# Criss-cross attention with residual over square feature maps

A Trainium2 kernel in raw Bass, and a series of changes to it. Each change is traced through the code, then its result is given.

For each batch the kernel projects x to q, k and v, scores every pixel against its row and its column, takes one joint softmax over both, and adds the scaled attended v to x. The asserts and the view of a PSUM bank as `CT` tiles of 128 fix C at 512 and H and W at 96, so `SCAN` and `PAIRS` are 24 and `GROUPS` is 192. Every engine runs a prologue that projects batch 0 and then a `Fori` loop, whose `batch` body interleaves the attention of batch b with the projection items of batch b + 1 and a scan of the magnitudes of a later batch through two `x_next` slots. That scan sets power-of-two scales for the fp16 high and low parts, and a matmul of `ident_bf` with `diag_bf` adds `MASKED` to the diagonal of the column scores. Cumulative semaphore counts, with initial increments for slots that start free, order the engines.

## The inputs

The reference program's inputs, by name, type and shape:

~~~text
x: float32 [8, 512, 96, 96]
L0_conv_Wq: float32 [64, 512]
L0_conv_bq: float32 [64]
L0_conv_Wk: float32 [64, 512]
L0_conv_bk: float32 [64]
L0_conv_Wv: float32 [512, 512]
L0_conv_bv: float32 [512]
L0_conv_gamma: float32 [1]
~~~

## The kernel

This version passes the check below. Parts that the changes do not touch are left out, as marked.

~~~python
from contextlib import ExitStack
import concourse.bass as bass
from concourse import mybir
F32 = mybir.dt.float32
F16 = mybir.dt.float16
BF16 = mybir.dt.bfloat16
I32 = mybir.dt.int32
ALU = mybir.AluOpType
ACT = mybir.ActivationFunctionType
AX_X = mybir.AxisListType.X
RMAX = bass.bass_isa.ReduceOp.max
P = 128
EXPONENT = 0x7F800000
TOP = 2.0 ** 14
TINY = 2.0 ** -40
MASKED = -1e30
ROW, COL = 0, 1
def criss_cross_attention(nc, x, wqkT, wvT, bqk, bv, gamma, out):
    B, C, H, W = x.shape
    L = H
    assert H == W and C % P == 0 and L <= P
    HW = H * W
    CT = C // P
    CQ = wqkT.shape[1] // 2
    assert 2 * CQ == P
    BLK = 256
    PT = BLK // P
    NB = HW // BLK
    assert BLK % P == 0 and NB % 2 == 0
    SUBS = PT + 1
    ITEMS = NB * SUBS
    G = 4
    NG = L // G
    NP = NG // 2
    PAIRS = 2 * NP
    TT = 2
    TP = CT // TT
    HALF = 2 * NG * TT
    GROUPS = TP * HALF
    VU = 6
    LOADS = GROUPS // TT
    assert LOADS % VU == 0 and CT % TT == 0
    CH = 2 * G * W
    NCH = HW // CH
    SCW = 1536
    SCAN = HW * CT // SCW
    NXT = 2
    AHEAD = 2
    OUTS = 3
    V_OUT = 3
    QK_PIECES = 8
    HEAD = 20
    STATS = 6
    TURN = 10
    S_ITEMS = HEAD + NP + STATS
    T_ITEMS = ITEMS - S_ITEMS
    DEAL = (T_ITEMS - TURN) // 2
    assert T_ITEMS == 2 * DEAL + TURN
    RES_LAG = 2
    STORE_LAG = 14
    PROLOGUE_LAG = 4
    PROLOGUE_SCAN = 4 + 3 * (SCAN - 1) + PROLOGUE_LAG
    assert PROLOGUE_SCAN + 10 < ITEMS
    x_blk = x.rearrange("b (t c) h w -> b c t (h w)", c=P)
    x_acc = x.rearrange("b (t c) h w -> b t c (h w)", c=P)
    x_scan = x.rearrange("b (p k) h w -> b p (k h w)", p=P)
    out_acc = out.rearrange("b (t c) h w -> b t c (h w)", c=P)
    vT = nc.dram_tensor("v_pixel_major", [B, HW, CT * 2 * P], F16, kind="Internal").ap()
# ... lines 69 to 72 left out
    qk = nc.dram_tensor("qk_halves", [B, 2, P, HW], F16, kind="Internal").ap()
    qk_store = qk.rearrange("b a p n -> b p a n")
    base = [(nc.sbuf_base + 63) // 64 * 64]
    def place(name, shape, dt, at=None):
        size = 1
        for n in shape[1:]:
            size *= n
        size *= 2 if dt in (BF16, F16) else 4
        where = base[0] if at is None else at
        t = nc.alloc_sbuf_tensor_at(name, shape, dt, offset=where)
        if at is None:
            step = 64 if size >= 64 else 32
            base[0] += (size + step - 1) // step * step
        return t, where
# ... lines 87 to 107 left out
    FIRST = 6
# ... lines 109 to 114 left out
    x_raw = [place(f"x_raw{s}", [P, CT, BLK], F32)[0] for s in range(2)]
    x_hi = [place(f"x_hi{s}", [P, CT, BLK], F16)[0] for s in range(2)]
    x_lo = [place(f"x_lo{s}", [P, CT, BLK], F16)[0] for s in range(2)]
    v_out = [place(f"v_out{k}", [P, CT, 2, P], F16)[0] for k in range(V_OUT)]
    qk_f32, _ = place("qk_f32", [P, BLK], F32)
    qk_pair = [place(f"qk_pair{s}", [P, 2, BLK], F16)[0] for s in range(2)]
    v_in = [place(f"v_in{u}", [L, G, TT, 2, P], F16)[0] for u in range(VU)]
    nmax, factor = {}, {}
    for o in (ROW, COL):
        nmax[o], at = place(f"nmax{o}", [L, L], F32)
        factor[o], _ = place(f"factor{o}", [L, L], F32, at=at)
    esum = {o: place(f"esum{o}", [L, L], F32)[0] for o in (ROW, COL)}
    ident, _ = place("ident", [L, L], F32)
# ... lines 128 to 144 left out
    S_FACTOR, O_FACTOR, SCALE_QK, SCALE_V, SCALE_X, BIAS_QK, EVAC_QK, EVAC_V = range(8)
# ... lines 146 to 150 left out
    with ExitStack() as ctx:
        pair = [ctx.enter_context(nc.psum_tensor(f"banks{2 * k}{2 * k + 1}", [P, 2, 512], F32)) for k in range(4)]
        bank = [pair[k // 2][:, k % 2, :] for k in range(8)]
        def sem(name):
            return ctx.enter_context(nc.semaphore(name))
# ... lines 156 to 162 left out
        w_hi_ready = sem("w_hi_ready")
        weights_split = sem("weights_split")
        waits_carried = sem("waits_carried")
        x_first_loaded = [sem(f"x_first_loaded{k}") for k in range(FIRST)]
        x_first_seen = sem("x_first_seen")
        x_next_loaded = [sem(f"x_next_loaded{s}") for s in range(NXT)]
        x_next_seen = [sem(f"x_next_seen{s}") for s in range(NXT)]
        xmax_own_ready = sem("xmax_own_ready")
        xmax_ready = sem("xmax_ready")
        scale_chain = sem("scale_chain")
        att_saved = sem("att_saved")
        proj_ready = sem("proj_ready")
        att_ready = sem("att_ready")
# ... lines 176 to 204 left out
        p_ready = sem("p_ready")
        v_loaded = [sem(f"v_loaded{u}") for u in range(VU)]
        o_mm = sem("o_mm")
        col_act = sem("col_act")
        col_dve = sem("col_dve")
        row_added = sem("row_added")
        res_added = [[sem(f"res_added{tt}_{c}") for c in range(NCH)] for tt in range(TT)]
        out_stored = [[sem(f"out_stored{tt}_{c}") for c in range(NCH)] for tt in range(TT)]
        QK_MM0, V_READY0, QK_READY0, SPLIT0, E0, P0, ONE0 = 2, 2, 2, 2, 2, 2, 1
        CHAIN = 7
        LINKS = 5
        ROUNDS = {"v": NB * PT // V_OUT, "x": NB // 2, "load": LOADS // VU}
        strip_bank = [bank[k][0:L, 0:G * L].rearrange("p (g l) -> p g l", g=G) for k in range(8)]
        pair_strips = [pair[2 + w][0:L, :, 0:G * L].rearrange("p u (g l) -> p u g l", g=G) for w in range(2)]
        out_bank = [bank[3 + k][:, 0:G * L].rearrange("p (g l) -> p g l", g=G) for k in range(OUTS)]
        T_BANK = 6
        stat = [bank[3][0:L, k * P:k * P + L] for k in range(3)]
        def strips_of(a):
            return {
                ROW: a[:, :].rearrange("c (h w) -> c h w", w=W),
                COL: a[:, :].rearrange("c (h w) -> c w h", w=W),
            }
        q_strips, k_hi_strips, k_lo_strips = strips_of(q_both), strips_of(k_hi), strips_of(k_lo)
        acc_strips = [strips_of(a) for a in acc]
        def wait_alone(eng, semaphore, value):
            eng.wait_ge(semaphore, value)
            eng.sem_inc(waits_carried, 1)
        def group_at(i):
            return i // HALF, (COL, ROW)[i // (NG * TT) % 2], i // TT % NG, i % TT
        def row_number(g):
            return g // HALF * (HALF // 2) + g % HALF - HALF // 2
        def col_number(g):
            return g // HALF * NG + g % HALF // TT
        def strips_at(j):
            return (COL, ROW)[j // NG], j % NG
        def pair_at(p):
            return (ROW, p) if p < NP else (COL, p - NP)
        def scan_at_pair(p):
            return range(p * SCAN // PAIRS, (p + 1) * SCAN // PAIRS)
        def groups_after(k, items):
            if not items:
                return range(k, k + 1)
            if k < DEAL:
                return range(k * HALF // DEAL, (k + 1) * HALF // DEAL)
            k -= DEAL + TURN
            return range(HALF + k * HALF // DEAL, HALF + (k + 1) * HALF // DEAL) if k >= 0 else range(0)
        block = ctx.enter_context(nc.Block())
        @block.sync
        def _(sp):
# ... lines 254 to 257 left out
            for tt in range(TT):
                for c in range(NCH):
                    sp.sem_inc(out_stored[tt][c], 16)
            sp.dma_start(wqk_raw[:, :, :], wqkT.rearrange("(t c) o -> c t o", c=P)).then_inc(weights_loaded, 16)
            sp.dma_start(wv_raw[:, :, :], wvT.rearrange("(t c) o -> c t o", c=P)).then_inc(weights_loaded, 16)
            sp.dma_start(bqk_col[:, :], bqk.rearrange("(c u) -> c u", u=1)).then_inc(weights_loaded, 16)
            with nc.allow_non_contiguous_dma(reason="a few columns of constants"):
                sp.dma_start(bv_col[:, :], bv.rearrange("(t c) -> c t", c=P)).then_inc(weights_loaded, 16)
                sp.dma_start(gamma_col[:, :], gamma.rearrange("(a u) -> a u", u=1).broadcast_to([P, 1])).then_inc(
                    weights_loaded, 16
                )
            def load_next(batch, scan, c):
                sp.wait_ge(x_next_seen[c % NXT], scan * (SCAN // NXT) + c // NXT + 1)
                for w in range(0, SCW, SCW // 2):
                    sp.dma_start(
                        x_next[c % NXT][:, w:w + SCW // 2], x_scan[batch, :, c * SCW + w:c * SCW + w + SCW // 2]
                    ).then_inc(x_next_loaded[c % NXT], 16)
            def load_qk(b):
                for s in range(2):
                    wait_alone(sp, qk_stored[s], (b + 1) * (ROUNDS["x"] * 16) + 16)
                for tt in range(TT):
                    for c in range(NCH):
                        wait_alone(sp, out_stored[tt][c], b * (TP * 16) + 16)
                for piece in range(QK_PIECES):
                    c = piece * 2 // QK_PIECES
                    px = slice(piece * HW // QK_PIECES, (piece + 1) * HW // QK_PIECES)
                    sp.dma_start(q_both[0:CQ, px], qk[b, 0, 0:CQ, px]).then_inc(qk_loaded[c], 16)
                    sp.dma_start(q_both[CQ:P, px], qk[b, 1, 0:CQ, px]).then_inc(qk_loaded[c], 16)
                    sp.dma_start(k_hi[0:CQ, px], qk[b, 0, CQ:P, px]).then_inc(qk_loaded[c], 16)
                    sp.dma_start(k_hi[CQ:P, px], qk[b, 0, CQ:P, px]).then_inc(qk_loaded[c], 16)
                    sp.dma_start(k_lo[0:CQ, px], qk[b, 1, CQ:P, px]).then_inc(qk_loaded[c], 16)
                    sp.dma_start(k_lo[CQ:P, px], qk[b, 1, CQ:P, px]).then_inc(qk_loaded[c], 16)
            def load_v(b, n):
                tp, o, h, _ = group_at(n * TT)
                u = n % VU
                if n >= VU:
                    sp.wait_ge(o_mm, b * GROUPS + (n - VU + 1) * TT + ONE0)
                sp.dma_start(
                    v_in[u][:, :, :, :, :].rearrange("p s y a c -> p s (y a c)"),
                    vT_load[o][b, tp, :, h * G:(h + 1) * G, :],
                ).then_inc(v_loaded[u], 16)
            def store_chunk(b, g):
                tp, o, h, tt = group_at(g)
                px = slice(h // 2 * CH, (h // 2 + 1) * CH)
                sp.wait_ge(res_added[tt][h // 2], b * (TP * 16) + tp * 16 + 16)
                sp.dma_start(out_acc[b, tp * TT + tt, :, px], acc[tt][:, px]).then_inc(out_stored[tt][h // 2], 16)
            def batch(b, items):
                load_qk(b)
                if items:
                    for c in range(NXT):
                        load_next((b + 2) % B, b + 1, c)
                for t in range(V_OUT):
                    wait_alone(sp, v_stored[t], (b + 1) * (ROUNDS["v"] * 16) + 16)
                wait_alone(sp, o_mm, b * GROUPS + ONE0)
                for n in range(VU):
                    load_v(b, n)
                for p in range(PAIRS):
                    if items:
                        for c in scan_at_pair(p):
                            if c + NXT < SCAN:
                                load_next((b + 2) % B, b + 1, c + NXT)
                for g in range(GROUPS):
                    tp, o, h, tt = group_at(g)
                    if tt and g // TT + VU < LOADS:
                        load_v(b, g // TT + VU)
                    if g % HALF >= STORE_LAG:
                        tp, o, h, tt = group_at(g - STORE_LAG)
                        if o == ROW and h % 2:
                            store_chunk(b, g - STORE_LAG)
                    if g % HALF == HALF - 1:
                        for last in range(g - STORE_LAG + 1, g + 1):
                            if group_at(last)[2] % 2:
                                store_chunk(b, last)
            with sp.Fori(0, SCAN // FIRST) as i:
                for k in range(FIRST):
                    sp.wait_ge(x_first_seen, i * FIRST + k + 1)
                    sp.dma_start(
                        x_first[k][:, :], x_scan[0, :, bass.ds((i * FIRST + k) * SCW, SCW)]
                    ).then_inc(x_first_loaded[k], 16)
            for c in range(SCAN):
# ... lines 338 to 341 left out
            for tt in range(TT):
                for c in range(NCH):
                    sp.wait_ge(out_stored[tt][c], B * (TP * 16) + 16)
        @block.gpsimd
        def _(pool):
            pool.sem_inc(qk_ready, QK_READY0)
            nc.gpsimd.memset(ident[:, :], 0.0).then_inc(ident_zero, 1)
            nc.gpsimd.memset(diag_bf[:, :, :], 0.0).then_inc(ident_zero, 1)
            pool.wait_ge(ident_zero, 2)
            nc.gpsimd.affine_select(
                out=ident[:, :], in_=ident[:, :], compare_op=ALU.not_equal, fill=1.0, base=0,
                pattern=[[-1, L]], channel_multiplier=1,
            ).then_inc(consts_set, 1)
# ... lines 355 to 357 left out
            ).then_inc(consts_set, 1)
            pool.wait_ge(consts_set, 2)
            nc.gpsimd.tensor_copy(ident_bf[:, :], ident[:, :]).then_inc(consts_set, 1)
            pool.wait_ge(consts_set, 3)
            pool.wait_ge(wmax_own_ready, 1)
            nc.gpsimd.partition_all_reduce(wmax[:, :], wmax_own[:, :], P, RMAX).then_inc(wmax_ready, 1)
            pool.wait_ge(wmax_ready, 1)
            def reduce_xmax(scan):
                wait_alone(pool, xmax_own_ready, scan + 1)
                nc.gpsimd.partition_all_reduce(xmax[:, :], xmax_own[:, :], P, RMAX).then_inc(xmax_ready, 1)
                wait_alone(pool, xmax_ready, scan + 1)
            def low_qk(m, n):
                pool.wait_ge(qk_hi_ready, m * NB + n + 1)
                nc.gpsimd.tensor_tensor(
                    qk_pair[n % 2][:, 1, :], qk_f32[:, :], qk_pair[n % 2][:, 0, :], ALU.subtract
                ).then_inc(qk_ready, 1)
            def item(m, i):
                n, sub = divmod(i, SUBS)
                if sub == 0 and n > 0:
                    low_qk(m, n - 1)
                if sub == PT and n == NB - 1:
                    low_qk(m, n)
            def normalise(b, j):
                o, h = strips_at(j)
                if j == 0:
                    wait_alone(pool, factors_ready, b + 1)
                if j == NG:
                    wait_alone(pool, factor_row_ready, b + 1)
                strips = prob[o][:, h * G:(h + 1) * G, :]
                nc.gpsimd.tensor_tensor(
                    strips, strips, factor[o][:, h * G:(h + 1) * G].unsqueeze(2).to_broadcast([L, G, L]), ALU.mult,
                ).then_inc(e_grp_ready, 1)
            def add_residual(b, g):
                tp, o, h, tt = group_at(g)
                px = slice(h // 2 * CH, (h // 2 + 1) * CH)
                pool.wait_ge(row_added, b * (GROUPS // 2) + row_number(g) + 1 + ONE0)
                pool.dma_start(
                    acc[tt][:, px], x_acc[b, tp * TT + tt, :, px], accum_op=ALU.add
                ).then_inc(res_added[tt][h // 2], 16)
            def batch(b, items):
                LA = AHEAD + 2
                for k in range(HEAD):
                    if items:
                        item(b + 1, k)
                for p in range(NP):
                    if items:
                        item(b + 1, HEAD + p)
                for k in range(STATS):
                    if items:
                        item(b + 1, HEAD + NP + k)
                    if k == 4:
                        for j in range(2):
                            normalise(b, j)
                for j in range(2, LA):
                    normalise(b, j)
                for k in range(T_ITEMS if items else GROUPS):
                    if items:
                        item(b + 1, S_ITEMS + k)
                        if k == 4:
                            reduce_xmax(b + 2)
                    for g in groups_after(k, items):
                        tp, o, h, tt = group_at(g)
                        if tp == 0 and tt == 0 and g // TT + LA < 2 * NG:
                            normalise(b, g // TT + LA)
                        if g % HALF >= RES_LAG:
                            tp, o, h, tt = group_at(g - RES_LAG)
                            if o == ROW and h % 2:
                                add_residual(b, g - RES_LAG)
                        if g % HALF == HALF - 1:
                            for last in range(g - RES_LAG + 1, g + 1):
                                add_residual(b, last)
# ... lines 429 to 433 left out
            with pool.Fori(0, B - 1) as b:
                batch(b, True)
            batch(B - 1, False)
        @block.scalar
        def _(act):
            act.sem_inc(e_ready, E0)
            act.sem_inc(x_next_seen[1], 1)
            act.sem_inc(col_act, ONE0)
            act.wait_ge(w_scale_chain, 4)
            nc.scalar.activation(wqk_hi[:, :, :], wqk_raw[:, :, :], ACT.Copy, scale=w_scale[:, 0:1]).then_inc(
                w_hi_ready, 1
            )
            nc.scalar.activation(wv_hi[:, :, :], wv_raw[:, :, :], ACT.Copy, scale=w_scale[:, 1:2]).then_inc(
                w_hi_ready, 1
            )
            def load_block(m, n):
                act.wait_ge(x_split, m * NB + n - 2 + SPLIT0 + 1)
                act.dma_start(x_raw[n % 2][:, :, :], x_blk[m % B, :, :, n * BLK:(n + 1) * BLK]).then_inc(
                    x_loaded[n % 2], 16
                )
            def store_v(m, n, j):
                tile = n * PT + j
                k = tile % V_OUT
                act.wait_ge(v_ready, m * (NB * PT) + tile + 1 + V_READY0)
                act.dma_start(
                    vT[m, n * BLK + j * P:n * BLK + (j + 1) * P, :],
                    v_out[k][:, :, :, :].rearrange("p t a c -> p (t a c)"),
                ).then_inc(v_stored[k], 16)
            def store_qk(m, n):
                act.wait_ge(qk_ready, m * NB + n + 1 + QK_READY0)
                px = slice(n * BLK, (n + 1) * BLK)
                act.dma_start(qk_store[m, :, :, px], qk_pair[n % 2][:, :, :]).then_inc(qk_stored[n % 2], 16)
            def split_hi(m, n):
                if n == 0:
                    wait_alone(act, proj_ready, m + 1)
                act.wait_ge(x_loaded[n % 2], m * (ROUNDS["x"] * 16) + (n // 2 + 1) * 16)
                act.wait_ge(qk_mm, m * NB + n - 2 + QK_MM0 + 1)
                nc.scalar.activation(
                    x_hi[n % 2][:, :, :], x_raw[n % 2][:, :, :], ACT.Copy, scale=proj[:, SCALE_X:SCALE_X + 1]
                ).then_inc(x_hi_ready, 1)
            def high_v(m, n, j):
                tile = n * PT + j
                k = tile % V_OUT
                act.wait_ge(v_mm, m * (NB * PT) + tile + 1)
                act.wait_ge(v_stored[k], m * (ROUNDS["v"] * 16) + (tile // V_OUT) * 16 + 16)
                nc.scalar.activation(
                    v_out[k][:, :, 0, :], bank[tile % 2][:, :].rearrange("p (t c) -> p t c", t=CT), ACT.Copy,
                    scale=proj[:, EVAC_V:EVAC_V + 1],
                ).then_inc(v_hi_ready, 1)
            def see_next(scan, c):
                if c == 1:
                    wait_alone(act, xmax_own_ready, scan + 1)
                act.wait_ge(x_next_loaded[1], scan * (SCAN // NXT * 32) + (c // NXT + 1) * 32)
                nc.scalar.activation(
                    x_next[1][:, :], x_next[1][:, :], ACT.Abs, accum_out=xmax_blk[:, c:c + 1]
                ).then_inc(x_next_seen[1], 1)
            def high_qk(m, n):
                act.wait_ge(qk_evac, m * NB + n + 1 + ONE0)
                act.wait_ge(qk_stored[n % 2], m * (ROUNDS["x"] * 16) + (n // 2) * 16 + 16)
                nc.scalar.copy(qk_pair[n % 2][:, 0, :], qk_f32[:, :]).then_inc(qk_hi_ready, 1)
            def item(m, i):
                n, sub = divmod(i, SUBS)
                if sub == 0:
                    if n > 0:
                        high_qk(m, n - 1)
                    if n + 1 < NB:
                        split_hi(m, n + 1)
                if sub < PT:
                    high_v(m, n, sub)
                if sub > 0:
                    store_v(m, n, sub - 1)
                if sub == 1 and n > 0:
                    store_qk(m, n - 1)
                if i == 1:
                    load_block(m, 2)
                if sub == PT:
                    if n + 3 < NB:
                        load_block(m, n + 3)
                    elif n + 3 - NB < 2:
                        load_block(m + 1, n + 3 - NB)
                    if n == NB - 1:
                        high_qk(m, n)
                        store_qk(m, n)
            def exp_pair(b, p):
                o, q = pair_at(p)
                n = b * PAIRS + p
                act.wait_ge(nmax_ready, n + 1)
                for g in range(G):
                    strip = slice((q * 2 + 1) * G + g, (q * 2 + 1) * G + g + 1)
                    nc.scalar.activation(
                        prob[o][:, strip, :], strip_bank[5 + 2 * (p % 2)][:, g:g + 1, :], ACT.Exp,
                        scale=att[0:L, S_FACTOR:S_FACTOR + 1], bias=nmax[o][:, strip],
                        accum_out=esum[o][:, strip],
                    )
                act.wait_ge(s_shifted, n + 1)
                strips = slice(q * 2 * G, q * 2 * G + G)
                nc.scalar.activation(prob[o][:, strips, :], prob[o][:, strips, :], ACT.Exp).then_inc(e_ready, 1)
            def high_parts(b, j):
                o, h = strips_at(j)
                act.wait_ge(pT_ready, b * (2 * NG) + j + 1)
                nc.scalar.activation(
                    parts[o][:, h * G:(h + 1) * G, 0, :], strip_bank[T_BANK + j % 2][:, :, :], ACT.Copy, scale=TOP
                ).then_inc(p_hi_ready, 1)
            def evacuate_column(b, g):
                tp, o, h, tt = group_at(g)
                if h == 0 and tp == 0:
                    wait_alone(act, s_ready, (b + 1) * PAIRS)
                if h == 0 and tp > 0:
                    for c in range(NCH):
                        wait_alone(act, out_stored[tt][c], b * (TP * 16) + tp * 16 + 16)
                act.wait_ge(o_mm, b * GROUPS + g + 1 + ONE0)
                nc.scalar.activation(
                    acc_strips[tt][COL][:, h * G:(h + 1) * G, :], out_bank[g % OUTS], ACT.Identity,
                    scale=att[:, O_FACTOR:O_FACTOR + 1], bias=gbv_col[:, tp * TT + tt:tp * TT + tt + 1],
                ).then_inc(col_act, 1)
            def batch(b, items):
                wait_alone(act, att_ready, b + 1)
                for k in range(HEAD):
                    if items:
                        item(b + 1, k)
                for p in range(PAIRS):
                    if items and p < NP:
                        item(b + 1, HEAD + p)
                    exp_pair(b, p)
                    if items:
                        for c in scan_at_pair(p):
                            if c % 2 == 1:
                                see_next(b + 1, c)
                for k in range(STATS):
                    if k == 2:
                        act.wait_ge(shift_ready, b + 1)
                        nc.scalar.activation(scaled[:, :, :], shift[:, :, :], ACT.Exp).then_inc(shift_exp, 1)
                    if items:
                        item(b + 1, HEAD + NP + k)
                for j in range(AHEAD):
                    high_parts(b, j)
                for k in range(T_ITEMS if items else GROUPS):
                    if items:
                        item(b + 1, S_ITEMS + k)
                    for g in groups_after(k, items):
                        tp, o, h, tt = group_at(g)
                        if tp == 0 and tt == 0 and g // TT + AHEAD < 2 * NG:
                            high_parts(b, g // TT + AHEAD)
                        if o == COL and tt == 0:
                            evacuate_column(b, g)
                if items:
                    split_hi(b + 2, 0)
            for n in range(2):
                load_block(0, n)
            split_hi(0, 0)
            for i in range(ITEMS):
                item(0, i)
                c, late = divmod(i - 4 - PROLOGUE_LAG, 3)
                if late == 0 and 0 <= c < SCAN and c % 2 == 1:
                    see_next(0, c)
            split_hi(1, 0)
            with act.Fori(0, B - 1) as b:
                batch(b, True)
            batch(B - 1, False)
        @block.vector
        def _(dve):
            dve.sem_inc(x_first_seen, FIRST)
            dve.sem_inc(x_next_seen[0], 1)
            dve.sem_inc(v_ready, V_READY0)
            dve.sem_inc(qk_evac, ONE0)
            dve.sem_inc(x_split, SPLIT0)
            dve.sem_inc(row_added, ONE0)
            dve.sem_inc(col_dve, ONE0)
            dve.sem_inc(p_ready, P0)
            dve.wait_ge(weights_loaded, 5 * 16)
            nc.vector.tensor_scalar(gbv_col[:, :], bv_col[:, :], gamma_col[:, 0:1], None, ALU.mult).then_inc(
                const_chain, 1
            )
# ... lines 607 to 611 left out
            dve.wait_ge(const_chain, 3)
            nc.vector.tensor_scalar(wmax_own[:, 0:2], bound[:, 0:2], float(C), None, ALU.mult).then_inc(
                wmax_own_ready, 1
            )
            def w_step(k, ins):
                ins.then_inc(w_scale_chain, 1)
                dve.wait_ge(w_scale_chain, k)
# ... lines 619 to 634 left out
            def make_scales(scan, has_earlier=True):
                def step(k, ins):
                    ins.then_inc(scale_chain, 1)
                    dve.wait_ge(scale_chain, scan * CHAIN + k)
                dve.wait_ge(xmax_ready, scan + 1)
                nc.vector.tensor_scalar(bound[:, 1:2], xmax[:, :], wmax[:, 1:2], TINY, ALU.mult, ALU.max)
                nc.vector.tensor_scalar(bound[:, 2:3], xmax[:, :], TINY, None, ALU.max)
                step(1, nc.vector.tensor_scalar(bound[:, 0:1], xmax[:, :], wmax[:, 0:1], wmax[:, 2:3], ALU.mult, ALU.add))
                step(2, nc.vector.tensor_scalar(bound[:, 0:1], bound[:, 0:1], 1.0, None, ALU.max))
                step(3, nc.vector.tensor_scalar(
                    floor2[:, :].bitcast(I32), bound[:, :].bitcast(I32), EXPONENT, None, ALU.bitwise_and
                ))
                step(4, nc.vector.tensor_scalar(unscale[:, :], floor2[:, :], 1.0 / TOP, None, ALU.mult))
                step(5, nc.vector.reciprocal(scales_next[:, SCALE_QK:SCALE_X + 1], unscale[:, :]))
                nc.vector.scalar_tensor_tensor(
# ... lines 650 to 693 left out
            def item(m, i):
                n, sub = divmod(i, SUBS)
                if sub == 1 and n + 1 < NB:
                    split_lo(m, n + 1)
                if sub < PT:
                    low_v(m, n, sub)
                else:
                    evac_qk(m, n)
            def sum_even(b, p):
                o, q = pair_at(p)
                dve.wait_ge(e_ready, b * PAIRS + p + 1 + E0)
                strips = slice(q * 2 * G, q * 2 * G + G)
                nc.vector.tensor_reduce(esum[o][:, strips], prob[o][:, strips, :], AX_X, ALU.add).then_inc(
                    esum_even, 1
                )
            def score_pair(b, p):
                o, q = pair_at(p)
                n = b * PAIRS + p
                both, even = slice(q * 2 * G, (q + 1) * 2 * G), slice(q * 2 * G, q * 2 * G + G)
                dve.wait_ge(s_ready, n + 1)
                nc.vector.tensor_reduce(
                    nmax[o][:, both].rearrange("p (u g) -> p u g", u=2), pair_strips[p % 2], AX_X, ALU.max,
                    negate=True,
                ).then_inc(nmax_raw, 1)
                if p > 0:
                    sum_even(b, p - 1)
                dve.wait_ge(nmax_raw, n + 1)
                nc.vector.tensor_scalar(
                    nmax[o][:, both], nmax[o][:, both], att[0:L, S_FACTOR:S_FACTOR + 1], None, ALU.mult
                ).then_inc(nmax_ready, 1)
                dve.wait_ge(nmax_ready, n + 1)
                nc.vector.scalar_tensor_tensor(
                    out=prob[o][:, even, :], in0=strip_bank[4 + 2 * (p % 2)][:, :, :],
                    scalar=att[0:L, S_FACTOR:S_FACTOR + 1],
                    in1=nmax[o][:, even].unsqueeze(2).to_broadcast([L, G, L]), op0=ALU.mult, op1=ALU.add,
                ).then_inc(s_shifted, 1)
            def low_parts(b, j):
                o, h = strips_at(j)
                dve.wait_ge(p_hi_ready, b * (2 * NG) + j + 1)
                nc.vector.scalar_tensor_tensor(
                    out=parts[o][:, h * G:(h + 1) * G, 1, :], in0=strip_bank[T_BANK + j % 2][:, :, :], scalar=TOP,
                    in1=parts[o][:, h * G:(h + 1) * G, 0, :], op0=ALU.mult, op1=ALU.subtract,
                ).then_inc(p_ready, 1)
            def evacuate_column(b, g):
# ... lines 738 to 741 left out
                if h == 0 and tp > 0:
                    for c in range(NCH):
                        wait_alone(dve, out_stored[tt][c], b * (TP * 16) + tp * 16 + 16)
                dve.wait_ge(o_mm, b * GROUPS + g + 1 + ONE0)
                nc.vector.tensor_scalar(
# ... lines 747 to 749 left out
            def add_row(b, g):
                tp, o, h, tt = group_at(g)
                if h == 0 and tt == 0:
                    wait_alone(dve, col_act, b * (TP * NG) + (tp + 1) * NG + ONE0)
                if h == 0 and tt == 1:
                    wait_alone(dve, col_dve, b * (TP * NG) + (tp + 1) * NG + ONE0)
                dve.wait_ge(o_mm, b * GROUPS + g + 1 + ONE0)
                a = acc_strips[tt][ROW][:, h * G:(h + 1) * G, :]
# ... lines 758 to 761 left out
            def see_next(scan, c):
                if c == 0:
                    wait_alone(dve, xmax_own_ready, scan + 1)
                dve.wait_ge(x_next_loaded[c % NXT], scan * (SCAN // NXT * 32) + (c // NXT + 1) * 32)
                nc.vector.tensor_reduce(
                    xmax_blk[:, c:c + 1], x_next[c % NXT][:, :], AX_X, ALU.max, apply_absolute_value=True
                ).then_inc(x_next_seen[0], 1)
            def see_all(scan):
                for s in range(NXT):
                    wait_alone(dve, x_next_seen[s], (scan + 1) * (SCAN // NXT) + 1)
                nc.vector.tensor_reduce(xmax_own[:, :], xmax_blk[:, :], AX_X, ALU.max).then_inc(xmax_own_ready, 1)
            def joint(b):
                link = b * LINKS
                dve.wait_ge(stats_T, b + 1)
                row_nmax, row_esum = stat[0], stat[1]
                nc.vector.tensor_tensor(njoint[:, :], row_nmax, nmax[COL][:, :], ALU.min).then_inc(dve_chain, 1)
                dve.wait_ge(dve_chain, link + 1)
                nc.vector.tensor_tensor(shift[:, ROW, :], njoint[:, :], row_nmax, ALU.subtract)
                nc.vector.tensor_tensor(shift[:, COL, :], njoint[:, :], nmax[COL][:, :], ALU.subtract).then_inc(
                    shift_ready, 1
                )
            def factors(b):
# ... lines 784 to 790 left out
                dve.wait_ge(dve_chain, link + 3)
                nc.vector.tensor_tensor(njoint[:, :], shift[:, ROW, :], shift[:, COL, :], ALU.add).then_inc(dve_chain, 1)
                dve.wait_ge(dve_chain, link + 4)
                nc.vector.reciprocal(shift[:, ROW, :], njoint[:, :]).then_inc(dve_chain, 1)
# ... lines 795 to 799 left out
            def factor_row(b):
                dve.wait_ge(factor_T, b + 1)
                nc.vector.tensor_copy(factor[ROW][:, :], stat[2]).then_inc(factor_row_ready, 1)
            def batch(b, items):
                wait_alone(dve, row_added, b * (GROUPS // 2) + ONE0)
                wait_alone(dve, col_act, b * (TP * NG) + ONE0)
                wait_alone(dve, proj_ready, b + 2)
                nc.vector.tensor_copy(att[:, :], att_next[:, :]).then_inc(att_ready, 1)
                dve.wait_ge(att_ready, b + 1)
                for k in range(HEAD):
                    if items:
                        item(b + 1, k)
                for p in range(PAIRS):
                    if items and p < NP:
                        item(b + 1, HEAD + p)
                    score_pair(b, p)
                    if items:
                        for c in scan_at_pair(p):
                            if c % 2 == 0:
                                see_next(b + 1, c)
                for k in range(STATS):
                    if k == 0:
                        sum_even(b, PAIRS - 1)
                    if k == 1:
                        joint(b)
                    if k == 2:
                        factors(b)
                    if k == 3:
                        factor_row(b)
                        if items:
                            see_all(b + 1)
                    if items:
                        item(b + 1, HEAD + NP + k)
                for j in range(AHEAD):
                    low_parts(b, j)
                for k in range(T_ITEMS if items else GROUPS):
                    if items:
                        item(b + 1, S_ITEMS + k)
                        if k == 10:
                            make_scales(b + 2)
                    for g in groups_after(k, items):
                        tp, o, h, tt = group_at(g)
                        if tp == 0 and tt == 0 and g // TT + AHEAD < 2 * NG:
                            low_parts(b, g // TT + AHEAD)
                        if o == ROW:
                            add_row(b, g)
                        elif tt == 1:
                            evacuate_column(b, g)
                if items:
                    use_scales(b + 2)
                    split_lo(b + 2, 0)
            with dve.Fori(0, SCAN // FIRST) as i:
                for k in range(FIRST):
# ... lines 853 to 856 left out
                    ).then_inc(x_first_seen, 1)
            dve.wait_ge(x_first_seen, SCAN + FIRST)
            nc.vector.tensor_reduce(xmax_own[:, :], xmax_blk[:, :], AX_X, ALU.max).then_inc(xmax_own_ready, 1)
            make_scales(0, False)
            use_scales(0, False)
            split_lo(0, 0)
            for i in range(ITEMS):
                item(0, i)
                c, late = divmod(i - 4 - PROLOGUE_LAG, 3)
                if late == 0 and 0 <= c < SCAN and c % 2 == 0:
                    see_next(0, c)
                if i == PROLOGUE_SCAN + 1:
                    see_all(0)
                if i == ITEMS - 4:
                    make_scales(1)
            use_scales(1)
# ... lines 873 to 877 left out
        def _(pe):
# ... lines 879 to 889 left out
            def item(m, i):
                n, sub = divmod(i, SUBS)
                s = n % 2
                if sub == 0:
                    pe.wait_ge(x_split, m * NB + n + 1 + SPLIT0)
                if sub < PT:
                    tile = n * PT + sub
                    px = slice(sub * P, (sub + 1) * P)
                    pe.wait_ge(v_ready, m * (NB * PT) + tile - 2 + V_READY0 + 1)
                    three_products(
                        bank[tile % 2][:, :],
                        lambda t: (x_hi[s][:, t, px], x_lo[s][:, t, px]),
                        lambda t: (wv_hi[:, t, :], wv_lo[:, t, :]),
                    ).then_inc(v_mm, 1)
                else:
                    pe.wait_ge(qk_evac, m * NB + n + ONE0)
                    three_products(
                        bank[2][:, 0:BLK],
                        lambda t: (wqk_hi[:, t, :], wqk_lo[:, t, :]),
                        lambda t: (x_hi[s][:, t, :], x_lo[s][:, t, :]),
                    ).then_inc(qk_mm, 1)
            def score_pair(b, p):
                o, q = pair_at(p)
                if p == 0:
                    wait_alone(pe, row_added, b * (GROUPS // 2) + ONE0)
                    wait_alone(pe, qk_loaded[0], (b + 1) * (QK_PIECES // 2 * 96))
                if p == NP // 2:
                    wait_alone(pe, qk_loaded[1], (b + 1) * (QK_PIECES // 2 * 96))
                pe.wait_ge(e_ready, b * PAIRS + p - 2 + E0 + 1)
                for u in range(2):
                    dst = strip_bank[4 + 2 * (p % 2) + u]
                    for g in range(G):
                        strip = q * 2 * G + u * G + g
                        qs, kh, kl = q_strips[o][:, strip, :], k_hi_strips[o][:, strip, :], k_lo_strips[o][:, strip, :]
                        nc.tensor.matmul(dst[:, g, :], qs, kh, start=(o == ROW or g == 0), stop=False)
                        last = nc.tensor.matmul(dst[:, g, :], qs, kl, start=False, stop=(o == ROW))
                    if o == COL:
                        last = nc.tensor.matmul(dst, ident_bf[:, :], diag_bf[:, :, :], start=False, stop=True)
                last.then_inc(s_ready, 1)
            def transpose_group(b, j):
                o, h = strips_at(j)
# ... lines 931 to 958 left out
            def batch(b, items):
                for k in range(HEAD):
                    if items:
                        item(b + 1, k)
                for p in range(PAIRS):
                    if items and p < NP:
                        item(b + 1, HEAD + p)
                    score_pair(b, p)
                for k in range(STATS):
                    if items:
                        item(b + 1, HEAD + NP + k)
                    if k == 0:
                        pe.wait_ge(e_ready, (b + 1) * PAIRS + E0)
                        pe.wait_ge(esum_even, (b + 1) * PAIRS)
                        nc.tensor.transpose(stat[0], nmax[ROW][:, :], ident[:, :])
                        nc.tensor.transpose(stat[1], esum[ROW][:, :], ident[:, :]).then_inc(stats_T, 1)
                    if k == 2:
                        pe.wait_ge(factors_ready, b + 1)
                        nc.tensor.transpose(stat[2], factor_rowT[:, :], ident[:, :]).then_inc(factor_T, 1)
                wait_alone(pe, factor_row_ready, b + 1)
                for j in range(AHEAD):
                    transpose_group(b, j)
                for k in range(T_ITEMS if items else GROUPS):
                    if items:
                        item(b + 1, S_ITEMS + k)
                    for g in groups_after(k, items):
                        tp, o, h, tt = group_at(g)
                        if tp == 0 and tt == 0 and g // TT + AHEAD < 2 * NG:
                            transpose_group(b, g // TT + AHEAD)
                        attend(b, g)
# ... lines 989 to 993 left out
def kernel(x, L0_conv_Wq, L0_conv_bq, L0_conv_Wk, L0_conv_bk, L0_conv_Wv, L0_conv_bv, L0_conv_gamma):
# ... lines 995 to 1006 left out
    args = [
        nc.dram_tensor(n, a.shape, mybir.dt.from_np(a.dtype), kind="ExternalInput").ap() for n, a in arrays.items()
    ]
    out = nc.dram_tensor("out", arrays["x"].shape, F32, kind="ExternalOutput").ap()
# ... lines 1011 to 1013 left out
~~~

## The check

Each version is built for the chip and then run in the instruction-level simulator with its race detector on. The run must end, and the outputs must be finite and agree with the reference within bounds. A version can fail by a data race (a PSUM bank conflict among them), a semaphore race, a deadlock, NaN or inf, wrong values, a read of memory that it has not written, or a refusal by the build. The simulator fills memory that was never written with NaN and refuses most reads of bytes that still belong to an earlier tile.

## Change 1, to the kernel above

~~~diff
--- before.py
+++ after.py
@@ -13,7 +13,7 @@
 EXPONENT = 0x7F800000
 TOP = 2.0 ** 14
 TINY = 2.0 ** -40
-MASKED = -1e30
+MASKED = -1e38
 ROW, COL = 0, 1
 def criss_cross_attention(nc, x, wqkT, wvT, bqk, bv, gamma, out):
     B, C, H, W = x.shape
~~~

The change sets the constant `MASKED` to -1e38 in place of -1e30. Two things are to be checked: whether the value stays finite when held in `diag_bf` and accumulated with the column scores in PSUM, and whether its product with `S_FACTOR`, after `nmax` is added, reaches `ACT.Exp` as a value that gives zero and never NaN.

`diag_bf` is bf16, whose exponent range is that of fp32, and the matmul with `ident_bf` adds one `MASKED` per partition and strip. -1e38 plus a score stays inside 3.4e38, so PSUM is finite.

`S_FACTOR` undoes `SCALE_QK` on q and k, so it is `unscale` squared, with `unscale` equal to `floor2` / 2^14. At `floor2` = 2^15 it is 4, and 4e38 overflows. Odd columns of `xmax_blk` come from `ACT.Abs` with `accum_out`; the Trainium skill's page on ScalarE activation tables says that this output adds results along the free dim. For x of unit spread a column holds a sum of 1536 magnitudes, near 1226. Times 512 and a largest weight near 0.19 (spread 1/sqrt(512)), the bound is near 1.2e5, `floor2` is 2^16 and `S_FACTOR` 16.

Batch 0 takes its scale from vector's `x_first` scan, so batch 1 is the first to use these columns. At its first column pair, p = 12, `exp_pair` reads `strip_bank[5]`, and scaling turns the strip's 96 diagonal elements into -inf. The ScalarE page gives Exp of -inf as 0, so a chip is not harmed, but the check rejects the inf.

Verdict: it produces NaN or inf.

Result: the version produced NaN or inf.

~~~text
NonfiniteError: dt.float32@banks45_set+512:[[1024, 96], [1, 96]]_scaled_and_biased has 96 nonfinite elements, 1.0416666666666665%
~~~

## Change 2, to the kernel above

~~~diff
--- before.py
+++ after.py
@@ -815,8 +815,7 @@
                     score_pair(b, p)
                     if items:
                         for c in scan_at_pair(p):
-                            if c % 2 == 0:
-                                see_next(b + 1, c)
+                            see_next(b + 1, c)
                 for k in range(STATS):
                     if k == 0:
                         sum_even(b, PAIRS - 1)
@@ -863,7 +862,7 @@
             for i in range(ITEMS):
                 item(0, i)
                 c, late = divmod(i - 4 - PROLOGUE_LAG, 3)
-                if late == 0 and 0 <= c < SCAN and c % 2 == 0:
+                if late == 0 and 0 <= c < SCAN:
                     see_next(0, c)
                 if i == PROLOGUE_SCAN + 1:
                     see_all(0)
~~~

The change makes the vector block call `see_next` for every chunk, odd and even, while the scalar block keeps its calls for odd chunks. Two things are to be checked: whether each count of `x_next_seen[0]` awaited in `load_next` and `see_all` implies that the matching chunk in `x_next[0]` has been read, and whether the two engines' accesses to `x_next[1]` and the odd columns of `xmax_blk` are ordered.

Vector's `see_next` raises `x_next_seen[0]` on every call, so a scan adds 24 where `load_next` and `see_all` count 12. From the initial 1, chunks 0 and 1 bring it to 3, which is what `load_next` awaits for chunk 4, while chunk 2 may still be unread in `x_next[0]`. The count no longer stands for the read.

For chunk 1 both engines await `x_next_loaded[1]` at 32. Vector's `tensor_reduce` then reads `x_next[1]`, scalar's `ACT.Abs` overwrites it in place, and both write column 1 of `xmax_blk`. In the prologue each does so after its item 11. Scalar's waits on vector in that item, `v_ready` in `store_v` and `x_split` in `load_block`, reach only work of vector's item 10. Vector's reduce comes after its item 11, so nothing orders scalar's write against that read.

This data race on `x_next[1]` is met before the one on `x_next[0]`, because sync loads chunk 3, which awaits scalar's write of chunk 1, before chunk 4, which awaits vector's read of it.

Verdict: it fails with a data race.

Result: the version failed with a data race.

~~~text
RaceCondition: Single-core race (core 0)
WRITE(x_next1_55) without proper synchronization with prior op READ(x_next1_55) which is DVE instruction #68, but this WRITE is only synchronized with DVE instructions through #66.
Prior Instruction I-6752 : DVE TensorReduce wait:S[x_next_loaded1]>=32 out=[dt.float32@xmax_blk_107_set+1:[[24, 128], [1, 1]]] in=[dt.float32@x_next1_55_set:[[1536, 128], [1, 1536]]] op=AluOpType.max axis=AxisListType.X apply_absolute_value=True  update:S[x_next_seen0]++1
Current Instruction I-3232 : ACT Activation wait:S[x_next_loaded1]>=32 out=[dt.float32@x_next1_55_set:[[1536, 128], [1, 1536]], dt.float32@xmax_blk_107_set+1:[[24, 128], [1, 1]]] in=[dt.float32@x_next1_55_set:[[1536, 128], [1, 1536]], 0, 1, 0] func=ActivationFunctionType.Abs  update:S[x_next_seen1]++1
~~~

## Change 3, to the kernel above

~~~diff
--- before.py
+++ after.py
@@ -640,7 +640,7 @@
                 nc.vector.tensor_scalar(bound[:, 1:2], xmax[:, :], wmax[:, 1:2], TINY, ALU.mult, ALU.max)
                 nc.vector.tensor_scalar(bound[:, 2:3], xmax[:, :], TINY, None, ALU.max)
                 step(1, nc.vector.tensor_scalar(bound[:, 0:1], xmax[:, :], wmax[:, 0:1], wmax[:, 2:3], ALU.mult, ALU.add))
-                step(2, nc.vector.tensor_scalar(bound[:, 0:1], bound[:, 0:1], 1.0, None, ALU.max))
+                step(2, nc.vector.tensor_scalar(bound[:, 0:1], bound[:, 0:1], TINY, None, ALU.max))
                 step(3, nc.vector.tensor_scalar(
                     floor2[:, :].bitcast(I32), bound[:, :].bitcast(I32), EXPONENT, None, ALU.bitwise_and
                 ))
~~~

The change lowers the floor that `make_scales` applies to `bound[:, 0:1]` in step 2 from 1.0 to `TINY`. Two things are to be checked: whether `MASKED` times the `S_FACTOR` derived from `bound` stays negative enough to suppress the diagonal for the inputs of the check, and whether `unscale`, its reciprocal in `scales_next` and the values scaled by it stay finite and in range.

Step 1 puts `xmax` times `wmax[:, 0:1]` plus `wmax[:, 2:3]` into `bound[:, 0:1]`, and `wmax` carries `float(C)`, 512. Odd columns of `xmax_blk` are `accum_out` sums of 1536 magnitudes. For x of unit spread and weights of spread 1/sqrt(512), which peak near 0.19, the bound is near 1.2e5; from a plain maximum near 5 it would still be about 490. Both exceed 1.0, so step 2 returns the same number under either floor. `S_FACTOR`, `unscale` squared, is 16 or 2^-12, and `MASKED` becomes -1.6e31 or -2.4e26, for which `ACT.Exp` gives zero. At the floor itself, with a factor of 2^-108, -1e30 would shrink to -0.003, but these bounds lie far above it.

`unscale` is `floor2` / 2^14. Even a `floor2` of 2^-40 gives 2^-54, a reciprocal of 2^54 and a square of 2^-108, all normal fp32 numbers; columns 1 and 2 of `bound` already had this floor. The bound is below twice `floor2`, so q and k scaled by 2^14 / `floor2` stay under 2^15, inside fp16's 65504.

Verdict: it passes the check.

Result: the version passed the check.
